# A change to a kernel

A Trainium2 kernel in raw Bass. Each change is traced through the code before it is run; then its result is given, and at the end why.

## The inputs

From the reference program:

~~~python
kernel_name = 'mk_gnn_resnorm_d2_gnn_r32_39ccb6'
~~~

The reference program's inputs, by name, type and shape:

~~~text
x: float32 [50000, 128]
src: int32 [25000]
dst: int32 [25000]
edge_attr_64: float32 [25000, 64]
L0_gnn_Wq: float32 [128, 128]
L0_gnn_bq: float32 [128]
L0_gnn_Wk: float32 [128, 128]
L0_gnn_bk: float32 [128]
L0_gnn_Wv: float32 [128, 128]
L0_gnn_bv: float32 [128]
L0_gnn_Wb: float32 [64, 1]
L0_gnn_bb: float32 [1]
L0_gnn_Wo: float32 [128, 128]
L0_gnn_bo: float32 [128]
L1_gnn_W: float32 [128, 128]
L1_gnn_a: float32 [256, 1]
~~~

## The kernel

This version passes the check below. Parts that the changes do not touch are left out, as marked.

~~~python
import concourse.bass as bass
from concourse import mybir
from contextlib import ExitStack
def gnn_kernel(nc, x, src, dst, edge_attr, Wq, bq, Wk, bk, Wv, bv, Wb, bb, Wo, bo, W1, a1, out):
    fp32 = mybir.dt.float32
    i32 = mybir.dt.int32
    bf16 = mybir.dt.bfloat16
    ALU = mybir.AluOpType
    ACT = mybir.ActivationFunctionType
    AX = mybir.AxisListType.X
    P = 128
    N, D = x.shape
    NE = src.shape[0]
    ED = edge_attr.shape[1]
    H = 8
    HD = D // H
    G = 4
    TILES = -(-NE // (P * G)) * G
    GROUPS = TILES // G
    EP = P * TILES
    ROW = TILES + 1
    LASTROW = NE - (P - 1) * TILES
    ROWS = N // P // (GROUPS - 1)
# ... lines 24 to 26 left out
    GW = G * D
    BW = ROWS * D
    DH = D + 1
# ... lines 30 to 32 left out
    SLOPE = 0.2
    LEAD = 6
    AHEAD = 6
    FIRST = 2 - AHEAD
    XS, XD, XDT, YB, NI, NX, NO, SB, XI = 4, 8, 2, 4, 3, 3, 2, 7, 4
    NA = 5
    FIX_ROWS = 6
    SOURCES = 20
    EB = 7
    assert GROUPS % EB == 0
    CAPS = ((0, 12), (12, 24), (24, 36), (36, 42), (42, 48), (48, GROUPS))
# ... lines 44 to 47 left out
    x1_all = nc.dram_tensor("x1_all", (N + P * ROW, D), fp32).ap()
    x1d_rows = x1_all[N:N + P * ROW, :]
# ... lines 50 to 62 left out
    def landed(k, ring):
        return 16 * sum(len(spans(j)) for j in range(k % ring, k + 1, ring))
    END = GROUPS - 1
    TAIL = END - 2
    BASE = GROUPS - 3
    HEAD = 8
    def edge(g):
        return 0 <= g < GROUPS
    def batch(b):
        return edge(b) or edge(b + AHEAD)
    def nth(b):
        return b + AHEAD + 1
    with ExitStack() as ctx:
        def sb(name, shape, dt=fp32):
            return ctx.enter_context(nc.sbuf_tensor(name, shape, dt))
        def sem(name):
            return ctx.enter_context(nc.semaphore(name))
        def sems(name, ring):
            return [sem(f"{name}{u}") for u in range(ring)]
        psum = ctx.enter_context(nc.psum_tensor("psum", [P, 8 * 512], fp32))
        bank = [psum[:, i * 512:(i + 1) * 512] for i in range(8)]
        bo_all = bank[4][:, 384:384 + D]
        h_res = sb("h_res", [P, TILES * DH])
        taken = [0]
        def phase1(width):
            lo = taken[0]
            taken[0] += width
            assert taken[0] <= TILES * DH
            return h_res[:, lo:taken[0]]
# ... lines 92 to 99 left out
        ident = sb("ident", [P, P])
# ... lines 101 to 105 left out
        w1 = sb("w1", [P, DH])
# ... lines 107 to 131 left out
        pen_pad = sb("pen_pad", [P, TILES])
# ... lines 133 to 136 left out
        ends_f, ends_prev = early(ROW), early(ROW)
        ends_diff = sb("ends_diff", [P, ROW + 1])
        diff_high, diff_low = sb("diff_high", [P, ROW + 1], bf16), sb("diff_low", [P, ROW + 1], bf16)
        thr = sb("thr", [P, 1])
        place_i = sb("place_i", [P, ROW], i32)
        place = sb("place", [P, ROW])
        src_b = sb("src_b", [P, SB, GW])
        reach = sb("reach", [P, 2, GW], bf16)
        match = sb("match", [P, G, ROW])
# ... lines 146 to 148 left out
        xs = sb("xs", [P, XS, GW])
        xsT = sb("xsT", [P, 2, GW])
        yb = sb("yb", [P, YB, GW])
        node_in = sb("node_in", [P, NI, BW])
# ... lines 153 to 182 left out
        node_x1 = ring(NX, BW)
# ... lines 184 to 187 left out
        s_dst = sb("s_dst", [P, TILES])
        dots = sb("dots", [P, GW])
        x1d_in = sb("x1d_in", [P, XI, GW])
        logit, logit2, att = (sb(n, [P, TILES + 1]) for n in ("logit", "logit2", "att"))
        min_p, max_p, min_all = sb("min_p", [P, 1]), sb("max_p", [P, 1]), sb("min_all", [1, 1])
        fall_p, inv_sum, part_scale = (sb(n, [P, 1]) for n in ("fall_p", "inv_sum", "part_scale"))
        sum_wide = dots[:, 0:P]
        xa, agg = src_b[:, 0:2, :], src_b[:, 2:2 + NA, :]
        lead_min = logit[:, TILES:TILES + 1]
# ... lines 197 to 215 left out
        got_src, got_dst = sems("got_src", XS), sems("got_dst", XD)
        attr_in, node_loaded = sems("attr_in", 2), sems("node_loaded", NI)
        x1_stored, out_stored, x1d_stored = sems("x1_stored", NX), sems("out_stored", NO), sems("x1d_stored", YB)
# ... lines 219 to 234 left out
        fix_got, fix_pe, fix_act, fix_dve, fix_log, fix_stored = (
            sem("fix_got"), sem("fix_pe"), sem("fix_act"), sem("fix_dve"), sem("fix_log"), sem("fix_stored"))
        src_in = sems("src_in", SB)
        rows_mm, found_done, row_done = sem("rows_mm"), sem("found_done"), sem("row_done")
        got_x1 = sems("got_x1", XS)
        x1_T, x1_turned, h_mm, h_kept = sem("x1_T"), sem("x1_turned"), sem("h_mm"), sem("h_kept")
        x1d_got, dots_done = sems("x1d_got", XI), sem("dots_done")
        last_applied = sem("last_applied")
        late_loaded, late_applied, late_stored = sems("late_loaded", NI), sem("late_applied"), sems("late_stored", NO)
        last_x1, s_src_done = sem("last_x1"), sem("s_src_done")
        min_col, spread_pe, spread_dve = sem("min_col"), sem("spread_pe"), sem("spread_dve")
# ... lines 246 to 257 left out
        lead, tail = slice(0, BASE * G), slice(BASE * G, TILES)
        block = ctx.enter_context(nc.Block(no_gpsimd_drain=True))
        def wait(eng, s, value):
            if value > 0:
                eng.wait_ge(s, value)
        def tile(a, t):
            return a[:, t * D:(t + 1) * D]
        def five(a):
            return a.rearrange("p (h t) -> p h t", t=G + 1)
        def slot(a, t):
# ... lines 268 to 279 stand in the diff
        def out_count(o):
            return 16 * sum(len(spans(ON_TIME[i])) for i in range(o % NO, o + 1, NO))
        def out_landed(u):
            return out_count(max(range(u, len(ON_TIME), NO)))
        class Chain:
            def __init__(self, eng, s):
                self.eng, self.sem, self.k = eng, s, 0
            def put(self, ins):
                ins.then_inc(self.sem, 1)
                self.k += 1
                return self.k
            def link(self, ins):
                self.eng.wait_ge(self.sem, self.put(ins))
# ... lines 293 to 296 left out
        def load_x1d(sp, g, landed):
            sp.dma_start(x1d_in[:, g % XI, :], edge_group(x1d_rows, g)).then_inc(landed[g % XI], 16)
        @block.sync
        def _(sp):
# ... lines 301 to 319 left out
            def move_nodes(to, of, k, done):
                for lo, hi in spans(k):
                    sp.dma_start(to[lo:hi, :], of[lo:hi, :]).then_inc(done, 16)
            def load_nodes(k):
                wait(sp, x1_applied, k - NI + 1)
                move_nodes(node_in[0:parts(k), k % NI, :], node_chunk(x, k), k, node_loaded[k % NI])
            load_nodes(0)
            load_nodes(1)
            for to, w in ((wq, Wq), (wk, Wk), (wv, Wv), (wo, Wo)):
                sp.dma_start(to[:, :], w).then_inc(consts_in, 16)
            sp.dma_start(w1[:, 0:D], W1).then_inc(consts_in, 16)
# ... lines 331 to 339 left out
            def load_attributes(b):
                cols = slice(b * EB * G * ED, (b + 1) * EB * G * ED)
                to = edge_in[:, b % 2, :]
                rows = edge_attr[0:(P - 1) * TILES, :].rearrange("(p t) e -> p (t e)", t=TILES)
                sp.dma_start(to[0:112, :], rows[0:112, cols]).then_inc(attr_in[b % 2], 16)
                sp.dma_start(to[112:P - 1, :], rows[112:P - 1, cols]).then_inc(attr_in[b % 2], 16)
                width = min(cols.stop, LASTROW * ED) - cols.start
                if width > 0:
                    last_row = edge_attr[(P - 1) * TILES:NE, :].rearrange("(p t) e -> p (t e)", p=1)
                    sp.dma_start(to[P - 1:P, 0:width], last_row[:, cols.start:cols.start + width])\
                        .then_inc(attr_in[b % 2], 16)
            def load_late(j):
                sp.dma_start(node_in[:, j % NI, :], node_chunk(x1_all, LATE[j])).then_inc(late_loaded[j % NI], 16)
            load_attributes(0)
            for s in range(FIRST, GROUPS + 4):
                g = s - 4
                if edge(g):
# ... lines 357 to 365 left out
                if edge(k) and (k < END or s == END + 1):
                    sp.wait_ge(x1_applied, k + 1)
                    move_nodes(node_chunk(x1_all, k), node_x1[0:parts(k), k % NX, :], k, x1_stored[k % NX])
                k = s + AHEAD - 6
                if edge(k) and not late(k):
                    o = out_no(k)
                    move_nodes(node_chunk(out, k), node_out[0:parts(k), o % NO, :], k, out_stored[o % NO])
                if s >= 0 and s % EB == EB - 4 and s // EB + 1 < GROUPS // EB:
                    load_attributes(s // EB + 1)
                if s == 5:
                    sp.dma_start(src_t[0:P * P].rearrange("(t p) -> t p", p=P), src_turn[:, 0, :]).then_inc(turn_out, 16)
                    sp.dma_start(src_t[P * P:TILES * P].rearrange("(t p) -> t p", p=P),
                                 src_turn[0:TILES - P, 1, :]).then_inc(turn_out, 16)
                if s == SOURCES:
                    sp.wait_ge(turn_out, 32)
# ... lines 381 to 388 stand in the diff
            sp.dma_start(x1d_rows.rearrange("(p t) d -> p t d", p=P)[:, TILES, :], x1f[:, :]).then_inc(fix_stored, 16)
            for u in range(NO):
                sp.wait_ge(out_stored[u], out_landed(u))
            ring_done(sp, x1d_stored, GROUPS, 1)
            for g in range(XI):
                load_x1d(sp, g, x1d_got)
            for s in range(GROUPS + 2):
                r = s + SB
                if edge(r):
                    sp.wait_ge(rows_mm, r - SB + 1)
                    load_sources(sp, r)
                if XI <= s < GROUPS:
                    sp.wait_ge(dots_done, s - XI + 1)
                    load_x1d(sp, s, x1d_got)
                j = s // 2 - 1
                if s % 2 == 0 and 0 <= j < len(LATE):
                    sp.wait_ge(late_applied, 2 * (j + 1))
                    sp.dma_start(node_chunk(out, LATE[j]), node_out[:, j % NO, :]).then_inc(late_stored[j % NO], 16)
                    if j + NI < len(LATE):
                        load_late(j + NI)
# ... lines 409 to 411 left out
            sp.wait_ge(dots_done, GROUPS)
            sp.wait_ge(last_x1, 16)
            for g in range(GROUPS):
                if g == XI:
                    sp.wait_ge(first_var, G)
                wait(sp, e_y, g - XI)
# ... lines 418 to 427 left out
        def _(pool):
# ... lines 429 to 435 left out
            pool.memset(ident[:, :], 0.0)
            pool.memset(head_sel[:, :], float(HD) ** -0.5).then_inc(built, 1)
            pool.wait_ge(built, 2)
            pool.affine_select(out=ident[:, :], in_=ident[:, :], compare_op=ALU.not_equal, fill=1.0,
# ... lines 440 to 446 left out
            pool.iota(place_i[:, :], pattern=[[1, ROW]], base=1, channel_multiplier=0).then_inc(built, 1)
            def gather(to, table, idx):
                return pool.indirect_dma_start(out=to, out_offset=None, in_=table,
                                               in_offset=bass.IndirectOffsetOnAxis(ap=idx, axis=0))
            last_node = pool.to_reg(N - 1)
            def scatter(table, rows, idx):
                return pool.indirect_dma_start(out=table, out_offset=bass.IndirectOffsetOnAxis(ap=idx, axis=0),
                                               in_=rows, in_offset=None, bounds_check=last_node, oob_is_err=False)
# ... lines 455 to 457 left out
            for g in range(GROUPS):
                if g == FIX:
                    gather(xf[:, :], x, carry_idx[:, 0:1]).then_inc(fix_got, 16)
                wait(pool, xs_T, g - XS + 1)
                for t, idx in enumerate(columns(src_tab, g)):
                    gather(tile(xs[:, g % XS, :], t), x, idx).then_inc(got_src[g % XS], 16)
                if g == 0:
                    pool.wait_ge(dst_list, 48)
                for t, idx in enumerate(columns(dst_tab, g)):
                    gather(tile(xd[:, g % XD, :], t), x, idx).then_inc(got_dst[g % XD], 16)
            pool.wait_ge(fix_dve, 1)
            pool.tensor_tensor(row_args[:, 0, :], max_row[:, 0:P], max_row[:, 1:P + 1], ALU.subtract).then_inc(fix_pool, 1)
            pool.wait_ge(fix_pool, 1)
            pool.tensor_tensor(row_args[:, 0, :], row_args[:, 0, :], whole_row[:, :], ALU.add).then_inc(fix_pool, 1)
            pool.wait_ge(sum_done, GROUPS)
            pool.tensor_tensor(caps[:, :, :, len(CAPS) - 1:],
                               runs[:, :, END, :].rearrange("p i (h t) -> p i h t", h=H)[:, :, :, 1:G + 1],
                               first_last[:, END * G:GROUPS * G].unsqueeze(1).unsqueeze(1).to_broadcast([P, 2, H, G]),
                               ALU.mult).then_inc(fix_pool, 1)
            pool.wait_ge(fix_dve, 5)
# ... lines 478 to 491 stand in the diff
            ring_done(pool, late_stored, len(LATE), 1)
            for g in range(GROUPS):
                if g == END:
                    ring_done(pool, agg_stored, GROUPS, 1)
                    gather(part[:, :], agg_rows, part_idx[:, 0:1]).then_inc(part_got, 16)
                for t, idx in enumerate(columns(at_last, g)):
                    if g == 0:
                        pool.wait_ge(first_applied, t + 1)
                    elif g <= 2 and t < G - 1:
# ... lines 501 to 503 left out
                    scatter(out, tile(yb[:, g % YB, :], t), idx).then_inc(e_scat[g % YB], 16)
# ... lines 505 to 507 left out
        def _(pe):
            mm, tr = nc.tensor.matmul, nc.tensor.transpose
            def add_bias(to, k):
                mm(to, ones_bf[:, :], bias_parts[:, k, :].unsqueeze(1).to_broadcast([96, G, D]),
                   start=True, stop=False)
            def turn_dst(g):
                pe.wait_ge(got_dst[g % XD], use(g, XD) * 16 * G)
                for t in range(G):
                    last = tr(bank[1][:, t * P:(t + 1) * P], tile(xd[:, g % XD, :], t), ident[:, :])
                last.then_inc(xd_T, 1)
            def turn_src(g):
                pe.wait_ge(got_src[g % XS], use(g, XS) * 16 * G)
                for t in range(G):
                    last = tr(bank[0][:, t * P:(t + 1) * P], tile(xs[:, g % XS, :], t), ident[:, :])
                last.then_inc(xs_T, 1)
            def keys(g):
                pe.wait_ge(xd_turned, g + 1)
                mm(bank[3], wk[:, :], xdT[:, g % XDT, :], start=True, stop=True).then_inc(k_mm, 1)
            def queries_of(g):
                pe.wait_ge(xs_turned, g + 1)
                mm(bank[2], wq[:, :], xsT[:, g % 2, :], start=True, stop=True).then_inc(q_mm, 1)
            def values(g):
                wait(pe, hv_done, g)
                add_bias(bank[5], 0)
                for t in range(G):
                    last = mm(tile(bank[5], t), tile(xdT[:, g % XDT, :], t), wv[:, :], start=False, stop=t == G - 1)
                last.then_inc(v_mm, 1)
            def scores(g):
                pe.wait_ge(prod_done, g + 1)
                for t in range(G):
                    last = mm(bank[4][:, t * H:(t + 1) * H], tile(prodT[:, g % 2, :], t), head_sel[:, :],
                              start=True, stop=True)
                last.then_inc(s_mm, 1)
            def turn_weighted(g):
                pe.wait_ge(hv_done, g + 1)
                for t in range(G):
                    last = tr(bank[7][:, t * P:(t + 1) * P], tile(hv[:, g % 2, :], t), ident[:, :])
                last.then_inc(hv_T, 1)
            def outputs(g):
                wait(pe, y_done, g)
# ... lines 548 to 551 left out
                pe.wait_ge(hv_turned, g + 1)
                for t in range(G):
                    last = mm(tile(bank[6], t), tile(hT[:, g % 2, :], t), wo[:, :], start=False, stop=t == G - 1)
                last.then_inc(o_mm, 1)
            def rows_first(to, g, tiles):
                lo, hi = tiles.start * D, tiles.stop * D
                mm(to[:, lo:hi], ones_bf[:, :], bias_parts[:, 1, :].unsqueeze(1).to_broadcast([96, len(tiles), D]),
                   start=True, stop=False)
                mm(to[:, lo:hi], ident[:, :], xd[:, g % XD, lo:hi], start=False, stop=False)
            def add_outputs(to, g, tiles, stop):
# ... lines 562 to 571 stand in the diff
                last.then_inc(rows_mm, 1)
            pe.wait_ge(consts_in, 16 * 11)
            pe.wait_ge(built, 4)
            tr(bank[7][:, 0:P], w1[:, 0:D], ident[:, :]).then_inc(prep_pe, 1)
            pe.wait_ge(prep_act, 1)
            mm(bank[7][:, P:P + D], a_wide[:, 1, :], w1T[:, :], start=True, stop=True)
            mm(bank[7][:, 3 * P:3 * P + D], a_wide[:, 0, :], w1T[:, :], start=True, stop=True)
            mm(bank[7][:, P + D:P + D + 1], w1T[:, :], a_col[:, 0:1], start=True, stop=True).then_inc(prep_pe, 1)
            for s in range(TAIL):
                turn_dst(s)
                if edge(s - 2):
# ... lines 583 to 587 left out
                if s == 1:
                    tr(bank[6][:, 0:P], src_f[:, 0:P], ident[:, :])
                    tr(bank[6][0:TILES - P, P:2 * P], src_f[:, P:TILES], ident[:, :])
                    tr(bank[6][0:H, 2 * P:3 * P], whole[:, :], ident[:, :]).then_inc(prep_pe, 1)
                if edge(s - 1):
# ... lines 593 to 615 left out
            tr(bank[2][:, 0:P], xf[:, :], ident[:, :]).then_inc(fix_pe, 1)
            scores(END)
            pe.wait_ge(max_done, GROUPS)
            tr(bank[4][0:H, 0:P], slot(run_max[:, END, :], G), ident[:, :]).then_inc(fix_pe, 1)
            values(END)
            pe.wait_ge(fix_act, 1)
            mm(bank[0][:, 0:P], ones_bf[:, :], bias_parts[:, 0, :], start=True, stop=False)
            mm(bank[0][:, 0:P], xfT[:, :], wv[:, :], start=False, stop=True).then_inc(fix_pe, 1)
            pe.wait_ge(sum_done, GROUPS)
            tr(bank[2][0:H, P:2 * P], slot(run_sum[:, END, :], G), ident[:, :]).then_inc(fix_pe, 1)
            pe.wait_ge(prod_done, GROUPS)
            pe.wait_ge(fix_dve, 1)
            tr(bank[0][:, 2 * P:2 * P + H], max_row[:, 0:P], ident[0:H, 0:H]).then_inc(fix_pe, 1)
# ... lines 629 to 632 left out
            tr(bank[2][:, 0:H], sum_row[:, 0:P], ident[0:H, 0:H]).then_inc(fix_pe, 1)
            pe.wait_ge(hv_turned, GROUPS)
            for t in halves:
                last = add_outputs(bank[last_bank(t.start)], END, t, t.stop - 1)
            last.then_inc(o_mm, 1)
            mm(bank[7][:, 0:P], ones_bf[:, :], bias_parts[:, 1, :], start=True, stop=False)
            mm(bank[7][:, 0:P], ident[:, :], xf[:, :], start=False, stop=False)
            pe.wait_ge(fix_dve, 5)
            tr(bank[0][:, P:2 * P], hvf[:, :], ident[:, :]).then_inc(fix_pe, 1)
            pe.wait_ge(fix_act, 4)
# ... lines 643 to 665 stand in the diff
            pe.wait_ge(spread_dve, 1)
            mm(bank[3][:, 0:1], ones[0:1, :], min_all[:, :], start=True, stop=True).then_inc(spread_pe, 1)
            pe.wait_ge(spread_dve, 2)
            pe.wait_ge(fall_done_p, 1)
            mm(bank[6][:, P:P + 1], sum_wide[:, :], fall_p[:, :], start=True, stop=True).then_inc(spread_pe, 1)
            for g in range(1, GROUPS):
                b = bank[g % 4]
                pe.wait_ge(x1d_back[g % XI], use(g, XI) * 16)
                mm(b, ident[:, :], x1d_in[:, g % XI, :], start=True, stop=False)
                pe.wait_ge(r_chain, (g + 1) * G)
                if g == 1:
                    pe.wait_ge(inv_ready, 1)
# ... lines 678 to 684 stand in the diff
                    for t in range(G):
                        last = mm(psum[:, 2048 + t * 256:2048 + t * 256 + D], tile(last_xT, t), w1[:, 0:D],
                                  start=True, stop=True)
                    last
            mm(bank[4][:, 0:P], tile(agg[:, END % NA, :], G - 1), ident_last[:, :], start=True, stop=True).then_inc(f_pe, 1)
            pe.wait_ge(f_dve, 1)
            tr(bank[5][:, 0:P], carryT[:, 0:P], ident[:, :]).then_inc(f_pe, 1)
        @block.scalar
        def _(act):
# ... lines 694 to 696 left out
            fn(bo_all, bo_row, ACT.Copy).then_inc(bias_kept, 1)
            def scale_rows(to, rows, n, tiles, scales, biases):
                for r in tiles:
                    kind = dict(func=ACT.Copy) if biases is None else dict(func=ACT.Identity, bias=biases[0:n, r:r + 1])
                    last = fn(tile(to, r), tile(rows, r), scale=scales[0:n, r:r + 1], **kind)
                return last
            HALVES = range(0, ROWS // 2), range(ROWS // 2, ROWS)
            def copy_dst(g):
                act.wait_ge(xd_T, g + 1)
                fn(xdT[:, g % XDT, :], bank[1], ACT.Copy).then_inc(xd_turned, 1)
            def copy_src(g):
                act.wait_ge(xs_T, g + 1)
                fn(xsT[:, g % 2, :], bank[0], ACT.Copy).then_inc(xs_turned, 1)
# ... lines 710 to 713 left out
            def deviations(b):
                act.wait_ge(var_done, nth(b))
                if not edge(b + AHEAD):
# ... lines 717 to 727 left out
            def out_half(k, half):
                if not edge(k) or late(k):
# ... lines 730 to 733 left out
                scale_rows(node_out[0:n, o % NO, :], node_x1[0:n, k % NX, :], n, HALVES[half], ratio[:, k, :], None)
# ... lines 735 to 737 left out
            def apply_rows(g):
                act.wait_ge(shift_done, nth(g))
                if g >= YB:
                    act.wait_ge(x1d_stored[g % YB], use(g - YB, YB) * 16)
# ... lines 742 to 744 left out
            def copy_weighted(g):
                act.wait_ge(hv_T, g + 1)
                fn(hT[:, g % 2, :], bank[7], ACT.Copy).then_inc(hv_turned, 1)
            def apply_nodes(k, rows=range(ROWS)):
                n, u = parts(k), nth(k - AHEAD) % 2
                act.wait_ge(shift_done, nth(k - AHEAD))
                if k >= NX:
                    act.wait_ge(x1_stored[k % NX], landed(k - NX, NX))
                last = scale_rows(node_x1[0:n, k % NX, :], node_in[0:n, k % NI, :], n, rows,
                                  rstd[:, u, G:NR], shift[:, u, G:NR])
                if rows.stop == ROWS:
                    last.then_inc(x1_applied, 1)
            for s in range(FIRST, TAIL):
                if s == 0:
                    act.wait_ge(prep_pe, 1)
                    fn(w1T[:, :], bank[7][:, 0:P], ACT.Copy).then_inc(prep_act, 1)
                if edge(s):
                    copy_dst(s)
                if edge(s - 1):
# ... lines 764 to 766 left out
                if edge(s):
# ... lines 768 to 770 left out
                if edge(s):
                    queries(s)
                if edge(s - 3):
                    apply_rows(s - 3)
                if s == 1:
                    act.wait_ge(prep_pe, 3)
                    fn(src_turn[:, 0, :], bank[6][:, 0:P], ACT.Copy)
                    fn(src_turn[0:TILES - P, 1, :], bank[6][0:TILES - P, P:2 * P], ACT.Copy).then_inc(prep_act, 1)
                    fn(whole_row[:, :], bank[6][0:H, 2 * P:3 * P], ACT.Copy).then_inc(prep_act, 1)
                if edge(s - 1):
                    copy_weighted(s - 1)
                if edge(s - 3 + AHEAD) and s < TAIL - 1:
# ... lines 783 to 808 left out
            fn(xfT[:, :], bank[2][:, 0:P], ACT.Copy).then_inc(fix_act, 1)
# ... lines 810 to 812 left out
            fn(row_args[:, :, :], row_args[:, :, :], ACT.Exp).then_inc(fix_act, 1)
            copy_weighted(END)
            act.wait_ge(fix_dve, 3)
            fn(fix_args[:, :, :], fix_args[:, :, :], ACT.Exp).then_inc(fix_act, 1)
            act.wait_ge(shift_done, nth(END - 1))
            act.wait_ge(x1d_stored[(END - 1) % YB], use(END - 1 - YB, YB) * 16)
# ... lines 819 to 821 left out
            fn(hfT[:, :], bank[0][:, P:2 * P], ACT.Copy).then_inc(fix_act, 1)
            deviations(END)
            act.wait_ge(shift_done, nth(END))
            act.wait_ge(x1d_stored[END % YB], use(END - YB, YB) * 16)
# ... lines 826 to 829 left out
            act.wait_ge(fix_log, 1)
            fn(frs[:, 0:1], flog[:, :], ACT.Exp, scale=-0.5).then_inc(fix_act, 1)
            act.wait_ge(fix_dve, 7)
            fn(x1f[:, :], bank[7][:, 0:P], ACT.Identity, bias=frs[:, 1:2], scale=frs[:, 0:1]).then_inc(fix_act, 1)
            def weigh(g, tiles=range(G)):
                wait(act, r_chain, (g - 1) * G)
                for t in tiles:
                    i = g * G + t
                    fn(tile(xa[:, g % 2, :], t), h_res[:, i * DH:i * DH + D], ACT.Copy, scale=att[:, i:i + 1])\
# ... lines 839 to 863 stand in the diff
                    act.wait_ge(exp_done, 1)
                    weigh(0)
            weigh(1)
            act.wait_ge(min_col, 2)
            fn(att[:, tail], logit[:, tail], ACT.Exp, bias=min_p[:, :], scale=-1.0, accum_out=exp_tail[:, :])
            fn(fold_p[:, :], lead_min, ACT.Exp, bias=min_p[:, :], scale=-1.0).then_inc(exp_done, 1)
            act.wait_ge(spread_pe, 2)
            fn(fall_p[:, :], bank[3][:, 0:1], ACT.Exp, bias=max_p[:, :]).then_inc(fall_done_p, 1)
            act.wait_ge(scale_done, 1)
            fn(ident_inv[:, :], ident[:, :], ACT.Copy, scale=scale_lead[:, :]).then_inc(inv_ready, 1)
# ... lines 874 to 885 left out
            for s in range(1, GROUPS):
                if edge(s + 2):
# ... lines 888 to 893 left out
                if s >= YB:
                    act.wait_ge(e_scat[s % YB], use(s - YB, YB) * 16 * G)
# ... lines 896 to 902 left out
                if s == 4:
                    fn(last_xT, bank[7], ACT.Copy).then_inc(last_turned, 1)
                if s == 6:
                    fn(h_res[:, END * G * DH:GROUPS * G * DH].rearrange("p (t d) -> p t d", t=G)[:, :, 0:D],
                       psum[:, 2048:3072].rearrange("p (t d) -> p t d", t=G)[:, :, 0:D], ACT.Copy)
# ... lines 908 to 914 left out
        def _(dve):
# ... lines 916 to 929 left out
            c.link(v.memset(ends_diff[:, ROW:ROW + 1], float(ROW)))
# ... lines 931 to 958 left out
            def keep_w1():
                v.tensor_copy(v_dst[:, :], bank[7][:, P:P + D])
                v.tensor_copy(v_src[:, :], bank[7][:, 3 * P:3 * P + D])
                v.tensor_copy(w1[:, D:DH], bank[7][:, P + D:P + D + 1]).then_inc(prep_dve, 1)
            def tables():
# ... lines 964 to 968 left out
                v.tensor_scalar(pen_pad[:, :], cur, float(N), BIG, ALU.is_ge, ALU.mult)
# ... lines 970 to 973 left out
                c.link(v.tensor_scalar(diag[:, :], ident[:, :], first[:, TILES - 1:TILES], None, ALU.mult))
# ... lines 975 to 995 left out
                v.scalar_tensor_tensor(ends_prev[:, TILES:ROW], prev_f[:, 0:1], 1.0, carry_f[:, 7:8], ALU.add, ALU.mult)
                v.scalar_tensor_tensor(ends_f[:, 0:TILES], cur, 1.0, ends_f[:, 0:TILES], ALU.add, ALU.mult)
                c.link(v.scalar_tensor_tensor(ends_f[:, TILES:ROW], dst_f[:, 0:1], 1.0, carry_f[:, 4:5], ALU.add, ALU.mult))
                c.link(v.tensor_tensor(ends_diff[:, 0:ROW], ends_f[:, :], ends_prev[:, :], ALU.subtract))
                v.tensor_scalar(part_tail, part_place, float(BASE * G), None, ALU.is_gt)
                v.tensor_scalar(part_lead, part_place, 0.0, None, ALU.is_gt)
                v.tensor_scalar(part_row, part_place, 1.0, -1.0, ALU.max, ALU.add)
                v.memset(ends_diff[0:1, ROW:ROW + 1], 0.0)
                c.link(v.tensor_copy(carry_idx[:, 1:2], carry_f[:, 6:7]))
                c.link(v.tensor_copy(diff_high[:, :], ends_diff[:, :]))
                v.tensor_tensor(part_lead, part_lead, part_tail, ALU.subtract)
                v.tensor_tensor(part_row, part_row, part_any, ALU.add)
                c.link(v.tensor_tensor(diff_low[:, :], ends_diff[:, :], diff_high[:, :], ALU.subtract))
# ... lines 1009 to 1014 stand in the diff
                dve.wait_ge(src_in[r % SB], use(r, SB) * 16)
                v.tensor_scalar(reach[:, r % 2, :], src_b[:, r % SB, :], thr[:, :], None, ALU.is_ge)
# ... lines 1017 to 1023 stand in the diff
                                                  scalar=src_up[:, r * G + t:r * G + t + 1], op0=ALU.is_equal,
                                                  in1=place[:, :], op1=ALU.mult, accum_out=found[:, u, t:t + 1])
                last.then_inc(found_done, 1)
                dve.wait_ge(found_done, r + 1)
                c.link(v.tensor_tensor(row_of[:, u, 1, :], row_of[:, u, 0, :], found[:, u, :], ALU.add))
                c.link(v.scalar_tensor_tensor(row_of[:, u, 2, :], found[:, u, :], 0.0, row_of[:, u, 1, :],
                                              ALU.is_gt, ALU.mult))
                v.tensor_tensor(row_tab[:, cols], row_of[:, u, 2, :], src_f[:, cols], ALU.add).then_inc(row_done, 1)
            def attr_products(g):
# ... lines 1033 to 1035 left out
                lo = (g % EB) * G * ED
                v.tensor_tensor(edge_mul[:, :].rearrange("p (t e) -> p t e", t=G),
                                edge_in[:, b % 2, lo:lo + G * ED].rearrange("p (t e) -> p t e", t=G),
                                wb_row[:, :].unsqueeze(1).to_broadcast([P, G, ED]), ALU.mult).then_inc(attr_mul, 1)
            def attr_sums(g):
                dve.wait_ge(attr_mul, g + 1)
                v.tensor_reduce(edge_bias[:, g % 4, :], edge_mul[:, :].rearrange("p (t e) -> p t e", t=G), AX,
# ... lines 1043 to 1085 left out
            def add_rows(g):
                dve.wait_ge(o_mm, g + 1)
                if g >= YB:
                    dve.wait_ge(x1d_stored[g % YB], use(g - YB, YB) * 16)
                v.tensor_tensor(yb[:, g % YB, :], xd[:, g % XD, :], bank[6], ALU.add).then_inc(y_done, 1)
            def row_moments(g):
# ... lines 1092 to 1095 left out
                for t in range(G):
                    rows = yb[:, g % YB, :] if g < END - 1 else bank[6] if g < END else bank[last_bank(t)]
                    last = v.bn_stats(nst[:, t, :], tile(rows, t))
                last.then_inc(y_stats, 1)
            def bias_nodes(k):
                n = parts(k)
                rows = node_in[0:n, k % NI, :].rearrange("p (r d) -> p r d", r=ROWS)
                dve.wait_ge(bias_kept, 1)
                dve.wait_ge(node_loaded[k % NI], landed(k, NI))
                v.tensor_tensor(rows, rows, bo_all[0:n, :].unsqueeze(1).to_broadcast([n, ROWS, D]), ALU.add)\
                    .then_inc(node_biased, 1)
            def node_moments(k):
                n = parts(k)
                dve.wait_ge(node_biased, k + 1)
                for r in range(ROWS):
                    last = v.bn_stats(nst[0:n, G + r, :], tile(node_in[0:n, k % NI, :], r))
                last.then_inc(node_stats, 1)
            def variances(b, between=None):
                if edge(b):
                    dve.wait_ge(y_stats, b + 1)
                if edge(b + AHEAD):
                    dve.wait_ge(node_stats, b + AHEAD + 1)
                wait(dve, shift_done, nth(b) - 1)
# ... lines 1119 to 1127 left out
            def shifts(b):
                k, u = b + AHEAD, nth(b) % 2
                dve.wait_ge(rstd_done, nth(b))
                width = NR if edge(k) else G
                if edge(k):
# ... lines 1133 to 1144 left out
            def cap_block(b):
                lo, hi = CAPS[b]
                n = hi - lo
                for i, run in enumerate((run_max, run_sum)):
                    mul = cap_mul[:, i * H * n * G:(i + 1) * H * n * G]
                    last = v.tensor_tensor(mul.rearrange("p (g h t) -> p g h t", h=H, t=G),
                                           run[:, lo:hi, :].rearrange("p g (h t) -> p g h t", h=H)[:, :, :, 1:G + 1],
                                           first_last[:, lo * G:hi * G].rearrange("p (g t) -> p g t", t=G)
# ... lines 1153 to 1155 left out
                for i in range(2):
                    mul = cap_mul[:, i * H * n * G:(i + 1) * H * n * G]
                    last = v.tensor_reduce(cap_part[:, i, 0:n * H], mul.rearrange("p (q t) -> p q t", t=G), AX, ALU.add)
                last.then_inc(cap_part_done, 1)
                dve.wait_ge(cap_part_done, b + 1)
                for i in range(2):
                    last = v.tensor_reduce(caps[:, i, :, b], cap_part[:, i, 0:n * H].rearrange("p (g h) -> p h g", h=H),
                                           AX, ALU.add)
                last
            for s in range(FIRST, TAIL):
                if edge(s):
                    attr_products(s)
                if edge(s - 3 + AHEAD):
                    node_moments(s - 3 + AHEAD)
                if edge(s):
# ... lines 1171 to 1173 left out
                if edge(s - 1):
# ... lines 1175 to 1178 left out
                if edge(s - 2):
                    add_rows(s - 2)
                if edge(s - 1):
# ... lines 1182 to 1186 left out
                if edge(s - 2):
                    row_moments(s - 2)
                if edge(s - 2 + AHEAD):
                    bias_nodes(s - 2 + AHEAD)
                if edge(s):
                    products(s)
                for b, (lo, hi) in enumerate(CAPS[:-2]):
# ... lines 1194 to 1207 left out
            for s in range(TAIL, END):
# ... lines 1209 to 1221 left out
                reach_of(s - TAIL)
# ... lines 1223 to 1250 left out
            c.link(v.tensor_reduce(cap[:, :, :].rearrange("p i h -> p (i h)"),
                                   caps[:, :, :, :].rearrange("p i h b -> p (i h) b"), AX, ALU.add))
# ... lines 1253 to 1256 left out
            dve.wait_ge(fix_act, 2)
# ... lines 1258 to 1261 left out
            dve.wait_ge(fix_act, 3)
# ... lines 1263 to 1276 left out
            shifts(END)
            dve.wait_ge(shift_done, nth(END))
            dve.wait_ge(x1d_stored[END % YB], use(END - YB, YB) * 16)
            for t in range(G // 2, G):
                u = nth(END) % 2
                last = v.tensor_scalar(tile(yb[:, END % YB, :], t), tile(bank[5], t), rstd[:, u, t:t + 1], shift[:, u, t:t + 1],
                                       ALU.mult, ALU.add)
            last.then_inc(last_applied, 1)
            dve.wait_ge(fix_act, 5)
# ... lines 1286 to 1292 stand in the diff
                for t in range(G):
                    last = v.tensor_tensor_reduce(out=dots[:, t * D:(t + 1) * D], in0=tile(x1d_in[:, g % XI, :], t),
# ... lines 1295 to 1313 stand in the diff
                if t == 0 and g >= NA:
                    dve.wait_ge(agg_stored[g % NA], use(g - NA, NA) * 16)
                    wait(dve, e_y, g - NA)
                prev = tile(agg[:, g % NA, :], t - 1) if t else tile(agg[:, (g - 1) % NA, :], G - 1)
                v.scalar_tensor_tensor(tile(agg[:, g % NA, :], t), prev, same_prev[:, g * G + t:g * G + t + 1],
                                       tile(xa[:, g % 2, :], t), ALU.mult, ALU.add).then_inc(r_chain, 1)
            def shift_of(i):
                dve.wait_ge(e_rstd, i)
                if i == 2:
                    dve.wait_ge(first_applied, G)
                wait(dve, e_applied, i - 2)
                v.scalar_tensor_tensor(shift[:, i % 2, 0:G], nmv[:, i % 2, :, 0], -1.0, rstd[:, i % 2, 0:G],
                                       ALU.mult, ALU.mult).then_inc(e_shift, 1)
            def moments(b):
                dve.wait_ge(e_y, b)
                wait(dve, e_var, b - 1)
# ... lines 1330 to 1332 left out
            def aggregates(b):
# ... lines 1334 to 1336 left out
                wait(dve, e_shift, b - 2)
                wait(dve, e_rstd, b - 2)
# ... lines 1339 to 1341 left out
            def first_rows(t):
                wait(dve, r_chain, t + 1)
                c.link(v.scalar_tensor_tensor(tile(yb[:, 0, :], t), tile(agg[:, 0, :], t), scale_lead[:, :],
                                              tile(x1d_in[:, 0, :], t), ALU.mult, ALU.add))
            def first_moments(t):
                c.link(v.bn_stats(nst[:, t, :], tile(yb[:, 0, :], t)))
                v.bn_aggr(nmv[:, 0, t, :], nst[:, t, :]).then_inc(first_var, 1)
            def first_shift(t):
                dve.wait_ge(first_rstd, t + 1)
# ... lines 1351 to 1369 stand in the diff
            running(0, 0)
            dve.wait_ge(spread_pe, 1)
            v.tensor_reduce(min_all[:, :], bank[2][0:1, 0:P], AX, ALU.min).then_inc(spread_dve, 1)
            dve.wait_ge(exp_done, 2)
            v.scalar_tensor_tensor(sum_wide[:, :], exp_lead[:, :].to_broadcast([P, P]), fold_p[:, :],
                                   exp_tail[:, :].to_broadcast([P, P]), ALU.mult, ALU.add).then_inc(spread_dve, 1)
            running(0, 1)
            running(0, 2)
            dve.wait_ge(fall_done_p, 1)
# ... lines 1379 to 1410 left out
            for s in range(3, GROUPS + 2):
                if edge(s):
# ... lines 1413 to 1415 left out
                if edge(s):
                    for t in range(1, G):
                        running(s, t)
                if edge(s - 1):
                    moments(s - 1)
                    aggregates(s - 1)
                if s == 3:
                    v.tensor_copy(chunkrow[:, :], bank[6][:, 0:P])
                    v.tensor_scalar(ident_last[:, :], ident[:, :], part_scale[:, :], None, ALU.mult).then_inc(inv_ready, 1)
                    c.link(v.tensor_tensor(same_prev[:, BASE * G:BASE * G + 1], same_prev[:, BASE * G:BASE * G + 1],
# ... lines 1426 to 1455 left out
~~~

## The check

Each version is built for the chip and then run in the instruction-level simulator with its race detector on. The run must end, and the outputs must be finite and agree with the reference within bounds. A version can fail by a data race, a semaphore race, a deadlock, NaN or inf, wrong values, a read of memory that it has not written, or a refusal by the build. The simulator fills memory that was never written with NaN and refuses most reads of bytes that still belong to an earlier tile.

## Change 1, to the kernel above

~~~diff
--- before.py
+++ after.py
@@ -268,12 +268,24 @@
             return five(a)[:, :, t]
         def last_bank(t):
             return 3 if t < G // 2 else 5
+        def x1_tile(i):
+            return h_res[:, i * DH:i * DH + D]
+        def look_up(r):
+            lo = 3072 if r >= LEAD and (r - LEAD) % 2 == 0 else 0
+            return psum[:, lo:lo + 1024].rearrange("p (t w) -> p t w", t=G)
+        def source_cols(g):
+            return look_up(g + 2 + LEAD)[:, :, ROW + 1:ROW + 2]
+        def row_bank(g):
+            return bank[2 + g % 4]
         def use(k, ring):
             return k // ring + 1
         def ring_done(eng, ring_sems, count, each):
             for u, s in enumerate(ring_sems):
                 uses = len(range(u, count, len(ring_sems)))
                 eng.wait_ge(s, 16 * each * uses)
+        def nodes_landed(eng):
+            for k in range(GROUPS - NX, GROUPS):
+                eng.wait_ge(x1_stored[k % NX], landed(k, NX))
         ON_TIME = [k for k in range(GROUPS) if not late(k)]
         def out_no(k):
             return sum(1 for j in ON_TIME if j < k)
@@ -381,8 +393,7 @@
                 if SOURCES <= s < SOURCES + SB:
                     load_sources(sp, s - SOURCES)
                 if s == GROUPS:
-                    for u in range(NX):
-                        pass
+                    nodes_landed(sp)
                     for j in range(NI):
                         load_late(j)
             sp.wait_ge(fix_act, FIX_ROWS)
@@ -478,14 +489,14 @@
             gather(yf[:, :], x, carry_idx[:, 0:1]).then_inc(fix_got, 16)
             pool.wait_ge(fix_got, 32)
             ring_done(pool, x1d_stored, GROUPS, 1)
-            for u in range(NX):
-                pass
+            nodes_landed(pool)
             pool.wait_ge(fix_stored, 16)
             for g in range(GROUPS):
                 pool.wait_ge(row_done, g + 1)
-                wait(pool, x1_T, g - XS + 1)
+                if g >= XS:
+                    pool.wait_ge(got_x1[g % XS], use(g - XS, XS) * 16 * G)
                 for t, idx in enumerate(columns(row_tab, g)):
-                    gather(tile(xs[:, g % XS, :], t), x1_all, idx)\
+                    gather(x1_tile(g * G + t), x1_all, idx)\
                         .then_inc(last_x1 if g == END and t == G - 1 else got_x1[g % XS], 16)
             for u in range(NO):
                 pool.wait_ge(out_stored[u], out_landed(u))
@@ -562,10 +573,14 @@
                 for t in tiles:
                     last = mm(tile(to, t), tile(hT[:, g % 2, :], t), wo[:, :], start=False, stop=t == stop)
                 return last
+            def look_up_free(r):
+                if r == LEAD:
+                    pe.wait_ge(fix_act, FIX_ROWS)
+                wait(pe, row_done, r if r < LEAD else r - 1)
             def rows_of(r):
-                wait(pe, row_done, r)
+                look_up_free(r)
                 for t in range(G):
-                    to = psum[:, (t // 2) * 512 + (t % 2) * 256:(t // 2) * 512 + (t % 2) * 256 + ROW + 1]
+                    to = look_up(r)[:, t, 0:ROW + 1]
                     lhs = reach[:, r % 2, t * P:(t + 1) * P]
                     mm(to, lhs, diff_high[:, :], start=True, stop=False)
                     last = mm(to, lhs, diff_low[:, :], start=False, stop=True)
@@ -643,23 +658,27 @@
             mm(bank[7][:, 0:P], hfT[:, :], wo[:, :], start=False, stop=True).then_inc(fix_pe, 1)
             for r in range(LEAD):
                 rows_of(r)
-            for s in range(GROUPS):
-                g = s - 1
+            for s in range(GROUPS + 1):
+                g = s - 2
                 if edge(g):
                     pe.wait_ge(x1_turned, g + 1)
-                    pair = 2048 + (g % 2) * 1024
+                    look_up_free(s + LEAD)
                     for t in range(G):
-                        last = mm(psum[:, pair + t * 256:pair + t * 256 + DH], tile(xsT[:, g % 2, :], t), w1[:, :],
-                                  start=True, stop=True)
-                    last.then_inc(h_mm, 1)
+                        last = mm(source_cols(g)[:, t, :], tile(xsT[:, g % 2, :], t), w1[:, D:DH], start=True, stop=True)
+                        rows = mm(tile(row_bank(g), t), tile(xsT[:, g % 2, :], t), w1[:, 0:D], start=True, stop=True)
+                    rows.then_inc(h_mm, 1)
+                    if s + LEAD >= GROUPS:
+                        last.then_inc(rows_mm, 1)
                 if s < END:
                     pe.wait_ge(got_x1[s % XS], use(s, XS) * 16 * G)
+                    wait(pe, h_kept, s - 3)
                     for t in range(G):
-                        last = tr(bank[2 + s % 2][:, t * P:(t + 1) * P], tile(xs[:, s % XS, :], t), ident[:, :])
+                        last = tr(tile(row_bank(s), t), x1_tile(s * G + t), ident[:, :])
                     last.then_inc(x1_T, 1)
                 if s + LEAD < GROUPS:
                     rows_of(s + LEAD)
             pe.wait_ge(h_kept, END)
+            pe.wait_ge(row_done, GROUPS + 1 + LEAD)
             mm(bank[6][:, 0:P], ones[:, :], diag[:, :], start=True, stop=True)
             pe.wait_ge(min_col, 2)
             tr(bank[2][0:1, 0:P], min_p[:, :], ident[:, :]).then_inc(spread_pe, 1)
@@ -678,7 +697,7 @@
                 mm(b, ident_inv[:, :] if g < BASE else ident_last[:, :], agg[:, g % NA, :], start=False, stop=True).then_inc(e_y, 1)
                 if g == 3:
                     for t in range(G):
-                        last = tr(bank[7][:, t * P:(t + 1) * P], tile(xs[:, END % XS, :], t), ident[:, :])
+                        last = tr(bank[7][:, t * P:(t + 1) * P], x1_tile(END * G + t), ident[:, :])
                     last
                 if g == 5:
                     pe.wait_ge(last_turned, 1)
@@ -839,25 +858,24 @@
                         .then_inc(xa_done, 1)
             for u in range(NO):
                 act.wait_ge(out_stored[u], out_landed(u))
-            for s in range(GROUPS):
-                g = s - 1
+            for s in range(GROUPS + 1):
+                g = s - 2
                 if s < END:
                     act.wait_ge(x1_T, s + 1)
-                    fn(xsT[:, s % 2, :], bank[2 + s % 2], ACT.Copy).then_inc(x1_turned, 1)
+                    fn(xsT[:, s % 2, :], row_bank(s), ACT.Copy).then_inc(x1_turned, 1)
                 if edge(g):
                     act.wait_ge(h_mm, g + 1)
-                    pair = 2048 + (g % 2) * 1024
-                    fn(h_res[:, g * G * DH:(g + 1) * G * DH].rearrange("p (t d) -> p t d", t=G),
-                       psum[:, pair:pair + 1024].rearrange("p (t d) -> p t d", t=G)[:, :, 0:DH], ACT.Copy)\
-                        .then_inc(h_kept, 1)
+                    rows = h_res[:, g * G * DH:(g + 1) * G * DH].rearrange("p (t d) -> p t d", t=G)
+                    fn(rows[:, :, 0:D], row_bank(g).rearrange("p (t d) -> p t d", t=G), ACT.Copy).then_inc(h_kept, 1)
                 j = s // 2
                 for half in (0, 1) if s == BASE else (s % 2,):
                     if j < len(LATE) and s <= BASE:
+                        act.wait_ge(late_loaded[j % NI], use(j, NI) * 16)
                         if j >= NO:
                             act.wait_ge(late_stored[j % NO], use(j - NO, NO) * 16)
                         scale_rows(node_out[:, j % NO, :], node_in[:, j % NI, :], P, HALVES[half], ratio[:, LATE[j], :], None)\
                             .then_inc(late_applied, 1)
-                if s == BASE + 1:
+                if s == BASE + 2:
                     act.wait_ge(min_col, 1)
                     fn(att[:, lead], logit[:, lead], ACT.Exp, bias=lead_min, scale=-1.0, accum_out=exp_lead[:, :])\
                         .then_inc(exp_done, 1)
@@ -1009,6 +1027,7 @@
                 c.link(v.tensor_copy(part_idx[:, :], part_row))
             def attr_count(b):
                 return sum(16 * (2 + (j * EB * G < LASTROW)) for j in range(b % 2, b + 1, 2))
+            s_src = h_res[:, :].rearrange("p (t d) -> p t d", d=DH)[:, :, D]
             def per_head(a):
                 return a.rearrange("p (t h) -> p h t", t=G)
             def reach_of(r):
@@ -1017,7 +1036,16 @@
             def rows_at(r):
                 u, cols = r % 2, slice(r * G, (r + 1) * G)
                 dve.wait_ge(rows_mm, r + 1)
-                pair = psum[:, 0:1024].rearrange("p (t w) -> p t w", t=G)
+                if edge(r + 2):
+                    reach_of(r + 2)
+                g = r - LEAD - 2
+                if g >= 0:
+                    kept = v.tensor_copy(s_src[:, g * G:(g + 1) * G], source_cols(g))
+                    if not edge(r):
+                        kept.then_inc(row_done, 1)
+                if not edge(r):
+                    return
+                pair = look_up(r)
                 v.tensor_tensor(row_of[:, u, 0, :], pair[:, :, ROW], src_less[:, cols], ALU.add)
                 for t in range(G):
                     last = v.scalar_tensor_tensor(out=match[:, t, :], in0=pair[:, t, 0:ROW],
@@ -1286,7 +1314,12 @@
             v.scalar_tensor_tensor(frs[:, 1:2], fmv[:, 0:1], -1.0, frs[:, 0:1], ALU.mult, ALU.mult).then_inc(fix_dve, 1)
             for r in range(LEAD):
                 rows_at(r)
-                reach_of(r + 2)
+            def logits(cols, least):
+                c.link(v.tensor_tensor(logit[:, cols], s_src[:, cols], s_dst[:, cols], ALU.add))
+                c.link(v.scalar_tensor_tensor(logit2[:, cols], logit[:, cols], SLOPE, logit[:, cols], ALU.mult, ALU.max))
+                c.link(v.scalar_tensor_tensor(logit[:, cols], logit2[:, cols], -1.0, pen_pad[:, cols], ALU.mult, ALU.add))
+                return v.tensor_reduce(least, logit[:, cols.start:max(cols.stop, TILES + 1) if cols.start else cols.stop],
+                                       AX, ALU.min)
             def dots_of(g):
                 dve.wait_ge(x1d_got[g % XI], use(g, XI) * 16)
                 wait(dve, dots_done, g)
@@ -1295,19 +1328,13 @@
                                                   in1=v_dst[:, :], scale=1.0, scalar=0.0, op0=ALU.mult, op1=ALU.add,
                                                   accum_out=s_dst[:, g * G + t:g * G + t + 1])
                 last.then_inc(dots_done, 1)
-            for s in range(GROUPS):
-                dots_of(s)
-                if s + LEAD < GROUPS:
-                    rows_at(s + LEAD)
-                if s + LEAD + 2 < GROUPS:
-                    reach_of(s + LEAD + 2)
-            s_src = h_res[:, :].rearrange("p (t d) -> p t d", d=DH)[:, :, D]
-            def logits(cols, least):
-                c.link(v.tensor_tensor(logit[:, cols], s_src[:, cols], s_dst[:, cols], ALU.add))
-                c.link(v.scalar_tensor_tensor(logit2[:, cols], logit[:, cols], SLOPE, logit[:, cols], ALU.mult, ALU.max))
-                c.link(v.scalar_tensor_tensor(logit[:, cols], logit2[:, cols], -1.0, pen_pad[:, cols], ALU.mult, ALU.add))
-                return v.tensor_reduce(least, logit[:, cols.start:max(cols.stop, TILES + 1) if cols.start else cols.stop],
-                                       AX, ALU.min)
+            for s in range(GROUPS + 1):
+                if edge(s):
+                    dots_of(s)
+                rows_at(s + LEAD)
+                if s == BASE + 1:
+                    dve.wait_ge(row_done, s + LEAD + 1)
+                    logits(lead, lead_min).then_inc(min_col, 1)
             def running(g, t):
                 dve.wait_ge(xa_done, g * G + (t if g == 0 else G - 1) + 1)
                 wait(dve, r_chain, g * G + t)
@@ -1351,19 +1378,18 @@
                 v.scalar_tensor_tensor(shift[:, 0, t:t + 1], nmv[:, 0, t:t + 1, 0], -1.0, rstd[:, 0, t:t + 1],
                                        ALU.mult, ALU.mult).then_inc(first_shift_done, 1)
             v.memset(agg[:, NA - 1, (G - 1) * D:G * D], 0.0)
-            dve.wait_ge(h_kept, BASE)
-            logits(lead, lead_min).then_inc(min_col, 1)
+            dve.wait_ge(dots_done, GROUPS)
             dve.wait_ge(got_x1[END % XS], use(END, XS) * 16 * G - 16)
             for t in range(G):
                 if t == G - 1:
                     dve.wait_ge(last_x1, 16)
                 i = END * G + t
-                last = v.tensor_tensor_reduce(out=dots[:, t * D:(t + 1) * D], in0=tile(xs[:, END % XS, :], t),
+                last = v.tensor_tensor_reduce(out=dots[:, t * D:(t + 1) * D], in0=x1_tile(i),
                                               in1=v_src[:, :], scale=1.0, scalar=0.0, op0=ALU.mult, op1=ALU.add,
                                               accum_out=h_res[:, i * DH + D:i * DH + DH])
             last.then_inc(s_src_done, 1)
             dve.wait_ge(s_src_done, 1)
-            dve.wait_ge(h_kept, END)
+            dve.wait_ge(row_done, GROUPS + 1 + LEAD)
             logits(tail, min_p[:, :]).then_inc(min_col, 1)
             dve.wait_ge(min_col, 2)
             v.tensor_scalar(max_p[:, :], min_p[:, :], -1.0, None, ALU.mult)
~~~

### Trace

1. Hunks in order.
- Helpers: `x1_tile`, `look_up` (banks 6/7 or 0/1), `source_cols`, `row_bank` (banks 2 to 5), `nodes_landed` (`x1_stored`).
- SP and Pool: `pass` loops become `nodes_landed`.
- Pool: gathers go to `h_res` instead of `xs`, with a wait on `got_x1` instead of `x1_T`.
- PE: `look_up_free`, split source/row products, loop one trip longer with g = s-2; final waits on `h_kept` and `row_done`; the END transpose reads `x1_tile`.
- ACT: `row_bank` copies, 128 columns kept per tile, a new `late_loaded` wait, first exp at `BASE + 2`.
- DVE: `reach_of` and the `s_src` copy move inside `rows_at`; `logits` moves into the loop; tail waits change.

2. Sizes. The last cap is (48, GROUPS), and Pool fills it from END alone, so GROUPS = 49, TILES = 196, ROW = 197, END = 48, BASE = 46. `source_cols` takes column 198 of a 256-wide strip. Two strips fill one bank, so every matmul output stays inside one bank. The lookup writes columns 0 to 197, and the source column is disjoint from it.

3. Does a later `start=True` destroy the source column? At s=2, g=0, PE writes column 198 of `look_up(8)`, then `rows_of(8)` opens groups in the same banks. The Trainium skill's PSUM page says `first_mm` clears bits over the bank, not data. Each source product is one complete matmul, and each high/low pair is closed before the next opens. The values stay.

4. Lookup banks reused too early? r=0..5 use banks 0/1 and wait `row_done` r. r=6 uses banks 6/7 and waits `fix_act` 6, which follows the ACT read of bank 7 for `x1f`. r=7 waits `row_done` 6, so `rows_at(5)` has left banks 0/1. r=8 waits 7, so `rows_at(6)` has left banks 6/7. From there the previous user is r-2, and the wait of r-1 names exactly its completion. The source product calls `look_up_free(s + LEAD)` before writing.

5. The weaker wait also had to cover `reach`. For r=20, PE waits `row_done` 19, raised at the end of `rows_at(18)`. That function issues `reach_of(20)` before its `row_done` instruction and after waiting `rows_mm` 19, so the old slot-0 contents have been read. `reach_of(0)` and `(1)` come from the TAIL..END loop. VectorE is a strict FIFO queue and the increment is on a later instruction, so the data is covered.

6. Counts. `rows_of` raises `rows_mm` 49 times; s=43..49 adds 7 through `last`, the t=3 source product, total 56. `rows_at` runs to r=55 and waits 56. `row_done` is 49 plus 7 from `kept`, total 56 = `GROUPS + 1 + LEAD`. At s=47 the wait is 54, after the copy for g=45, which ends at column 184 = BASE*G. This matches `lead`.

7. Row banks and `xsT`. At s=4, `tr` writes bank 2 and waits `h_kept` 1, meaning g=0 was copied. At s=2, rows for g=0 overwrite the transpose in bank 2 after `x1_turned` 1. ACT writes `xsT[s % 2]` after `x1_T` s+1, raised by a transpose behind the g=s-2 products in PE order, and the tensor page says MATMULs complete in order. First uses of banks 2 to 5 sit behind `got_x1[0]`, which needs `row_done` 1 and `fix_stored`, hence all fix work. The last trip is s=49, g=47, and `h_kept` reaches 48.

8. Gathers into `h_res`. Tile i fills columns i*129 to i*129+127. Element 128 belongs to the `s_src` copy, so those writers never meet. ACT overwrites group g only after `h_mm` g+1, behind the PE transposes of the same tiles. Is an early-phase tenant still alive? Pool first waits `x1d_stored`, `nodes_landed`, `fix_got` 32, `fix_stored` 16 and `row_done` 1. These cover node stores, ACT's fix work and DVE's work before `rows_at(1)`. `node_out`, stored under `out_stored`, has its declaration left out, as have `src_f`, `src_up` and `src_less`. The old code already wrote `h_res` from group 0 during the late `rows_at` trips, though later in time. Nothing printed shows a live tenant.

9. Semaphore ambiguity on `got_x1`. For g=4 Pool waits for 64 before adding to ring 0, so PE's wait for 64 is met only by round one. At END three tiles increment `got_x1[0]`: 13*64-16 = 816 is exact, and the fourth uses `last_x1`. `late_loaded` for j+3 is issued after `late_applied` 2(j+1), behind ACT's wait for j.

10. Could the loops lock? DVE trip s needs PE trip s. PE trip s needs ACT s-2, `row_done` s+5 (DVE s-2) and gather s, which needs `row_done` s+1. `reach_of(r+2)` inside `rows_at(r)` needs SP trip r-5, which needs `rows_mm` r-4, `dots_done` r-8 and at most ACT trip r-6. That ACT trip needs PE trip r-6, already met by `rows_mm` r+1. ACT's `late_stored` at 2j needs SP trip 2j-2, which waits for halves done by ACT trip 2j-1. That store is for j-2, so SP trip 2(j-2)+2 = 2j-2 waits `late_applied` 2(j-1), done at ACT trip 2j-3. ACT trip 48 waits `min_col` 1 from DVE trip 47, which needs PE 47. No cycle appears.

11. SP `nodes_landed` at s=49 follows the END store, which is issued at `s == END + 1` in the same trip by the printed condition; the assignment of k there is left out.

12. Aliases after moving `logits`. `weigh(0)` writes `src_b` slot 0 at ACT trip 48, after DVE trip 47. The last `reach_of` is r=48, issued in trip 40, and slot 0 was last read for r=42. `s_dst` for the lead is complete, because `dots_of(47)` waits `dots_done` 47. The tail waits `dots_done` 49 before rewriting `dots`, and `row_done` 56 before reading `s_src`.

13. Operands. `v.tensor_copy(s_src[:, g * G:(g + 1) * G], source_cols(g))` pairs [128, 4] with [128, 4, 1]. Element counts agree and there is one PSUM input, legal for VectorE. The Trainium skill does not say whether the builder compares ranks; `add_bias` already mixes a flat output with a three-dimensional moving operand, though for another instruction. The [128,1] product with `w1[:, D:DH]` is within limits, and 516-byte tile pitches keep fp32 alignment.

14. Bank 6 for the `diag` product: r=54 used it last and `row_done` 56 covers it. Bank 2 is free after `h_kept` 48. The END transpose at g==3 reads `x1_tile` after `min_col` 2, which DVE raised after `last_x1`.

15. Weighing: all counts, bank turns and slot reuses close. The riskiest new access is the gather into `h_res`, closed by `nodes_landed(pool)` with `pool.wait_ge(fix_stored, 16)`. Residual doubt sits in unseen tenants of `h_res` and in the rank mismatch of the copy. The forecast is a pass.

Verdict before the run: it passes the check (chance of passing: 77 in 100).

### Result

The version passed the check. It also gave the right result on a Trainium2 chip.

## Why change 1 passed

A near version failed with a data race:

~~~text
RaceCondition: Single-core race (core 0)
WRITE(dots) without proper synchronization with prior op WRITE(dots) which is DVE instruction #2705, but this WRITE is only synchronized with DVE instructions through #2703.
Prior Instruction I-13580 : DVE TENSOR_TENSOR_REDUCE wait:S[dots_done]>=48 out=[dt.float32@dots_set:[[512, 128], [1, 128]], dt.float32@s_dst_set+192:[[196, 128], [1, 1]]] in=[dt.float32@x1d_in_set:[[2048, 128], [1, 128]], dt.float32@v_dst_set:[[128, 128], [1, 128]], 0, 1] isa_opcode=174 verify=True op_name=TENSOR_TENSOR_REDUCE rd1_en=True subdim=0 shape=CustomDveShape.TTSS imm2=0.0 row=1 perf_max=0 stateful=False 
[cut]
~~~

From that version to this one:

~~~diff
--- before.py
+++ after.py
@@ -1379,4 +1379,5 @@
                                        ALU.mult, ALU.mult).then_inc(first_shift_done, 1)
             v.memset(agg[:, NA - 1, (G - 1) * D:G * D], 0.0)
+            dve.wait_ge(dots_done, GROUPS)
             dve.wait_ge(got_x1[END % XS], use(END, XS) * 16 * G - 16)
             for t in range(G):
~~~

Moving `logits(lead, lead_min)` into the trip `if s == BASE + 1:` is the most fragile part. In the kernel before the change, `logits` ran after the whole loop. Its `c.link` waits then stood between the last `dots_of` and the END reductions that write `dots` again. With GROUPS = 49 it now runs in trip 47, before `dots_of(48)`. After that come only the copies in `rows_at(54)` and `rows_at(55)` and one memset, and before the END reductions DVE waits on the completion of none of them.

The near version lacks only `dve.wait_ge(dots_done, GROUPS)`. Its message shows this. The prior write waits `S[dots_done]>=48` and has accumulator output `s_dst_set+192`, so it is group 48, t = 0, instruction #2705. The later write to `dots` is likely the END reduction at t = 0, ordered only through #2703, likely the last `c.link` inside `logits`. PE gives no cover either: its last `look_up_free`, at 55, waits `row_done` 54, raised in DVE trip 47.

The added wait needs 49, and the increment sits on the t = 3 reduction of group 48. The message shows that the checker wants a wait between these two VectorE writes to `dots`. The Trainium skill's VectorE page says the DRAIN is not a data-visibility fence, though it measures read-after-write.

The trace in hindsight. The forecast was right. Step 12 decided it: "The tail waits `dots_done` 49 before rewriting `dots`". It did not say that moving `logits` made that wait necessary.

Step 8 is false in "during the late `rows_at` trips": the old ACT loop kept group 0 at its trip s = 1, behind `rows_of(6)`. Step 10 is false in "`dots_done` r-8": `load_sources` precedes `load_x1d` in SP trip r-5, so the last such wait before it is r-9. It is also false in "ACT trip 2j-1": the value is 2j-3, as its next sentence gives.

Steps 8 and 11 rested on left-out lines. The pass settles, for the checker, the unseen tenants of `h_res` and the rank mismatch in the copy; the right result on the chip agrees.

To carry over. When a block containing same-engine waits is moved earlier in a DVE stream, list the buffers rewritten after its old place, and find for each the wait that now follows the last earlier write.
